# A change to a kernel

A Trainium2 kernel in raw Bass. Each change is traced through the code before it is run; then its result is given, and at the end why.

## The inputs

From the reference program:

~~~python
kernel_name = 'mk_adj_ffn_d1_adj_r2_495cfe'
_drawn_inputs = setup_inputs
def setup_inputs(seed: int=0):
    np.random.seed(seed)
    _w = jnp.asarray
    def _rec_inputs():
        import jax
        import jax.numpy as jnp
        _gk = jax.random.key(seed)
        x = 4.136e-05 + 0.9999 * jax.random.normal(jax.random.fold_in(_gk, 1), (2048, 256), jnp.float32)
        _a = jax.random.bernoulli(jax.random.fold_in(_gk, 2), 0.00195312, (2048, 2048))
        _a = jnp.logical_or(_a, jnp.swapaxes(_a, -1, -2))
        _af = _a.astype(jnp.float32)
        adj = _af
        return (x, adj)
    x, adj = _rec_inputs()
    def _L0_gnn_setup():
        import jax, jax.numpy as jnp
        import numpy as np
        N = 8192
        D_IN = 256
        D_OUT = 256
        AVG_DEG = 32.0
        key = jax.random.key(seed)
        k1, k2, k3, k4 = jax.random.split(key, 4)
        p = AVG_DEG / N
        adjacency = (jax.random.uniform(k1, (N, N)) < p).astype(jnp.float32)
        adjacency = jnp.maximum(adjacency, adjacency.T)
        node_degree = jnp.sum(adjacency, axis=1, keepdims=True) + 1.0
        x = jax.random.normal(k2, (N, D_IN), dtype=jnp.float32)
        W = jax.random.normal(k3, (D_IN, D_OUT), dtype=jnp.float32) * (1.0 / np.sqrt(D_IN))
        b = jax.random.normal(k4, (D_OUT,), dtype=jnp.float32) * 0.01
        return {'x': x, 'adjacency': adjacency, 'node_degree': node_degree, 'W': W, 'b': b}
    _L0_gnn_all = _L0_gnn_setup()
    _L0_gnn_in = {k: v for k, v in _L0_gnn_all.items() if k in ('W', 'b')}
    del _L0_gnn_all
    def _L0_ffn_setup():
        import jax, jax.numpy as jnp
        import numpy as np
        E = 8
        K = 1
        D = 256
        I = 1024
        B, T = (2, 1024)
        key = jax.random.key(seed)
        ks = jax.random.split(key, 7)
        s = 0.02
        x = jax.random.normal(ks[0], (B, T, D), jnp.float32)
        gate_w = jax.random.normal(ks[1], (E, D), jnp.float32) * s
        w1 = jax.random.normal(ks[2], (E, I, D), jnp.float32) * s
        w2 = jax.random.normal(ks[3], (E, D, I), jnp.float32) * s
        w3 = jax.random.normal(ks[4], (E, I, D), jnp.float32) * s
        sw1 = jax.random.normal(ks[5], (I, D), jnp.float32) * s
        sw2 = jax.random.normal(ks[6], (D, I), jnp.float32) * s
        return {'x': x, 'gate_w': gate_w, 'w1': w1, 'w2': w2, 'w3': w3, 'sw1': sw1, 'sw2': sw2}
    _L0_ffn_all = _L0_ffn_setup()
    _L0_ffn_in = {k: v for k, v in _L0_ffn_all.items() if k in ('gate_w', 'w1', 'w2', 'w3', 'sw1', 'sw2')}
    del _L0_ffn_all
    return {'x': x, 'adj': adj, 'L0_gnn_W': _L0_gnn_in['W'], 'L0_gnn_b': _L0_gnn_in['b'], 'L0_ffn_gate_w': _L0_ffn_in['gate_w'], 'L0_ffn_w1': _L0_ffn_in['w1'], 'L0_ffn_w2': _L0_ffn_in['w2'], 'L0_ffn_w3': _L0_ffn_in['w3'], 'L0_ffn_sw1': _L0_ffn_in['sw1'], 'L0_ffn_sw2': _L0_ffn_in['sw2']}
def setup_inputs(seed=0):
    import zlib
    import numpy as np
    out = dict(_drawn_inputs(seed))
    spreads = {}
    factors = {'L0_gnn_b': 8.0}
    for name, (base, spread) in spreads.items():
        noise = np.random.default_rng([zlib.crc32(name.encode()), seed]).standard_normal(out[name].shape)
        drawn = base * np.exp(spread * noise) if base else spread * noise
        out[name] = jnp.asarray(drawn.astype(out[name].dtype))
    for name, factor in factors.items():
        out[name] = (out[name] * factor).astype(out[name].dtype)
    return out
~~~

## The kernel

This version passes the check below. Parts that the changes do not touch are left out, as marked.

~~~python
from contextlib import ExitStack
import concourse.bass as bass
from concourse import mybir
F32 = mybir.dt.float32
F32R = mybir.dt.float32r
BF16 = mybir.dt.bfloat16
I32 = mybir.dt.int32
U32 = mybir.dt.uint32
ALU = mybir.AluOpType
ACT = mybir.ActivationFunctionType
AX_X = mybir.AxisListType.X
P = 128
BANK = 512
EPS = 1e-5
def gnn_moe(nc, x_in, adj_t, w_in, b_in, gate_t, experts, sw1_t, sw2_t, out):
    N, D = x_in.shape
    E = gate_t.shape[1]
    I = sw1_t.shape[1]
    NT = N // P
    KD = D // P
    NI = I // P
    QT = BANK // P
    NQ = NT // QT
    CJ = 2
    NC = NT // CJ
    RAW = 4
    TURN = NT - 4
    AR = 4
    HALF = 2 * P
    NB = 2 * NQ * NI
    STEPS = NT + E - 1
    WCOL = experts.shape[2]
    W2AT = 2 * KD * I
    EC = 12
    ECW = WCOL // EC
    ER = 4
    EP = [0, W2AT // 4, W2AT, WCOL]
    EUP = W2AT // ECW
    IH = I // BANK
    assert KD == 2 and IH == 2 and NT == NQ * QT and RAW % 2 == 0 and NC % RAW == 0
    ROW = D + 2
    REGION = N + P
    SPARE = E * REGION
    sorted_x = nc.dram_tensor("sorted_x", (SPARE + P, ROW), F32, kind="Internal").ap()
    XR = 4
# ... lines 46 to 48 left out
    def place(name, shape, dtype, at=None):
        n = size[dtype]
        for k in shape[1:]:
            n *= k
        n = (n + 31) // 32 * 32
        where = top if at is None else at
        t = nc.alloc_sbuf_tensor_at(name, shape, dtype, offset=where[0])
        where[0] += n
        assert where[0] <= nc.sbuf_usable_end, (name, where[0])
        return t
    resid = place("resid", [P, NT, D], F32)
    y_at = [top[0]]
    rows = place("rows", [P, NT, ROW], F32)
    norm = rows[:, :, 0:D]
# ... lines 63 to 73 left out
    ident = place("ident", [P, P], F32)
    ident_r = place("ident_r", [P, P], F32R)
    ones = place("ones", [P, P], BF16)
    before = place("before", [P, P], BF16)
# ... lines 78 to 83 left out
    upto = place("upto", [P, E, E], F32)
    eps = place("eps", [P, 1], F32)
    stats = place("stats", [P, QT, 6], F32)
    mv = place("mv", [P, QT, 2], F32)
    rstd = place("rstd", [P, QT], F32)
    std = place("std", [P, QT], F32)
    deg = place("deg", [P, QT], F32)
    dinv2 = place("dinv2", [P, QT], F32)
    logit = place("logit", [P, NT, E], F32)
    top1 = place("top1", [P, QT], F32)
    choice = place("choice", [P, QT], F32)
    hot = place("hot", [P, QT, E], F32)
    hot_b = place("hot_b", [P, NT, E], BF16)
# ... lines 97 to 140 left out
    bias = place("bias", [P, D], F32, front)
# ... lines 142 to 147 left out
    LAST = (NQ - 2) * 2 * NI
    EARLY_RANKS_AT, STD_AT, THIRD_RANKS_AT, XF_AT, GATE_AT, RANKS_AT = 9, 8, 9, 10, 13, 16
    LATE_TANH_AT = 16
    DVE_AT = 26
    EARLY, MORE = 4, 8
    FIRST_ROWS = 3
    STORE_FROM = 3 * EC + ER
    with ExitStack() as ctx:
        bank = [ctx.enter_context(nc.psum_tensor(f"bank{i}", [P, BANK], F32)) for i in range(8)]
        def acc(q, it):
            return bank[(4 if q % 2 else 0) + it]
        def other(q):
            return 0 if q % 2 else 4
        def xf_bank(q, b):
            return bank[other(q + 1) + b]
        def gate_bank(q):
            return bank[4 if q == NQ - 1 else other(q + 1) + 2]
        def logit_in(q):
            return bank[(4, 0, 7, 5)[q]][:, 0:QT * 2 * E]
        def rank_in(q, first, n):
            at = QT * 2 * E + first
            return bank[(4, 0, 7, 5)[q]][:, at:at + n]
        def degree_in(q):
            return bank[other(q) + (3 if q > 0 else 1)][:, 0:QT]
        def up_bank(m):
            stage = min(m // (2 * NI), NQ - 2)
            return bank[(4 if m >= (2 * NQ - 1) * NI else other(stage + 1)) + m % 2]
        def shared_bank(hq, k):
            if hq % 2:
                return acc(min(hq // 2 + 1, NQ - 1), 2 + k)
            return bank[other(min(hq // 2, NQ - 2) + 1) + 2 + k]
        def sem(name):
            return ctx.enter_context(nc.semaphore(name))
        x_loaded = [sem(f"x_loaded{g}") for g in range(NQ)]
        bias_loaded = sem("bias_loaded")
        w_loaded = sem("w_loaded")
        shared_loaded = sem("shared_loaded")
        gate_loaded = sem("gate_loaded")
        adj_loaded = [sem(f"adj_loaded{r}") for r in range(RAW)]
        consts = sem("consts")
        pool_self = sem("pool_self")
        dve_consts = sem("dve_consts")
        split_hi = sem("split_hi")
        split_lo = sem("split_lo")
        sw_hi_ok = sem("sw_hi_ok")
        sw_lo_ok = sem("sw_lo_ok")
        dve_self = sem("dve_self")
        var_ready = sem("var_ready")
        std_ready = sem("std_ready")
        ln_ready = sem("ln_ready")
        xnT_ps = sem("xnT_ps")
        xnT_hi_ok = sem("xnT_hi_ok")
        xnT_lo_ok = sem("xnT_lo_ok")
        z_ps = sem("z_ps")
        z_hi_ok = sem("z_hi_ok")
        z_ok = sem("z_ok")
        z_copied = sem("z_copied")
        bias_added = sem("bias_added")
# ... lines 206 to 257 left out
        def two_tiles(xfT, q, b):
            return xfT[:, q % 2, :, b * HALF:(b + 1) * HALF].rearrange("p k (t n) -> p t k n", t=2)
        def raw_at(e, c):
            slot = c % ER if isinstance(e, int) and e < 2 else c
            return slot, eraw[:, slot, :] if slot < ER else eraw_more[:, slot - ER, :]
        def raws_loaded(e, c):
            if isinstance(e, int) and e < 2:
                return (e * (EC // ER) + (c // ER + 1)) * 16
            return e * 16 + ((2 * (EC // ER) - 1) * 16 if c < ER else -16)
        def shared_piece(i, sw1, sw2):
            if i < 4:
                return sw1[:, i // 2, (i % 2) * BANK:(i % 2 + 1) * BANK]
            return sw2[:, 2 * (i - 4):2 * (i - 3)]
        def piece_bank(i):
            at = bank[2 + i % 2][:, :]
            return at if i < 4 else at.rearrange("p (a n) -> p a n", a=2)
        def xsT_in(s):
            if isinstance(s, int) and s == 0:
                return bank[1][:, 0:D]
            if isinstance(s, int) and s == 1:
                return bank[5][:, HALF:HALF + D]
            return bank[7][:, 0:D]
        block = ctx.enter_context(nc.Block())
        @block.sync
        def _(sp):
            def rows_of_x(g):
                sp.dma_start(resid[:, g * QT:(g + 1) * QT, :],
                             x_in[g * QT * P:(g + 1) * QT * P, :].rearrange("(t p) d -> p t d", p=P)
                             ).then_inc(x_loaded[g], 16)
            def chunk(q, c, n):
                if n is not None:
                    sp.wait_ge(adj_lo_ok, (n - RAW + 1) * CJ)
                    sp.wait_ge(adj_counted, (n - RAW + 1) * CJ)
                src = adj_t[c * CJ * P:(c + 1) * CJ * P, bass.ds(q * BANK, BANK)]
                sp.dma_start(araw[:, c % RAW, :, :], src.rearrange("(j p) i -> p j i", p=P)
                             ).then_inc(adj_loaded[c % RAW], 16)
            rows_of_x(0)
            for c in range(NC):
                if c + 1 < NQ:
                    rows_of_x(c + 1)
                chunk(0, c, c if c >= RAW else None)
            with sp.Fori(1, NQ) as q:
                for c in range(NC):
                    chunk(q, c, q * NC + c)
            def rows_of_out(first, last):
                sp.dma_start(out[first * P:last * P, :].rearrange("(t p) d -> p t d", p=P), resid[:, first:last, :]
                             ).then_inc(x2_stored, 16)
            sp.wait_ge(sh_free, NT // 2)
            rows_of_out(0, NT // 2)
            for e in range(E):
                for c in range(EC):
                    n = e * EC + c
                    if n == MORE:
                        sp.wait_ge(counted, 1)
                        for a in range(E):
                            row = sp.value_load(fill_row[0:1, a:a + 1], min_val=0, max_val=SPARE - P)
                            sp.dma_start(sorted_x[bass.ds(row, P), :], pad_row[:]).then_inc(filled, 16)
                    slot, to = raw_at(e, c)
                    if e == 2 and c == ER:
                        sp.wait_ge(sh_used, NB)
                    if e > 2:
                        sp.wait_ge(elo_ok, n - EC + 1)
                    elif n >= ER and slot < ER:
                        sp.wait_ge(elo_ok, n - ER + 1)
                    sp.dma_start(to, experts[e, :, c * ECW:(c + 1) * ECW]).then_inc(eraw_loaded[slot], 16)
                    if n == EC + 1:
                        sp.wait_ge(routed, 1)
                        sp.wait_ge(scattered, 16 * NT)
                        sp.wait_ge(filled, 16 * (E + 1))
                    if EC + 1 <= n < EC + 1 + FIRST_ROWS:
                        for i in range(n - EC - 1, n - EC):
                            row = sp.value_load(step_row[0:1, i:i + 1], min_val=0, max_val=SPARE)
                            sp.dma_start(xs[:, i, :], sorted_x[bass.ds(row, P), :]).then_inc(xs_loaded[i], 16)
                    if n == STORE_FROM:
                        sp.wait_ge(sh_free, 2 * 2 * NQ)
                    if STORE_FROM <= n < STORE_FROM + 3 * NT and (n - STORE_FROM) % 6 == 0:
                        t = NT // 2 + (n - STORE_FROM) // 6
                        rows_of_out(t, t + 1)
            sp.wait_ge(out_stored, 16 * STEPS)
        @block.gpsimd
        def _(pool):
            selfs = [0]
            def then_wait(ins):
                selfs[0] += 1
                ins.then_inc(pool_self, 1)
                pool.wait_ge(pool_self, selfs[0])
# ... lines 344 to 354 left out
            pool.affine_select(out=upto[:], in_=upto[:], compare_op=ALU.is_ge, fill=0.0, base=0,
                               pattern=[[1, E], [-1, E]], channel_multiplier=0).then_inc(consts, 1)
            pool.iota(e_less[:], pattern=[[0, NT], [1, E]], base=-E, channel_multiplier=0,
                      allow_small_or_imprecise_dtypes=True).then_inc(consts, 1)
            pool.iota(k128[:], pattern=[[0, E], [P, NT]], base=0, channel_multiplier=0,
                      allow_small_or_imprecise_dtypes=True).then_inc(consts, 1)
            pool.iota(s_iota[:], pattern=[[1, STEPS], [0, E]], base=0, channel_multiplier=0,
                      allow_small_or_imprecise_dtypes=True).then_inc(consts, 1)
            for start_of in (first_row, rank_base):
                pool.iota(start_of[:], pattern=[[REGION, E]], base=0, channel_multiplier=0,
                          allow_small_or_imprecise_dtypes=True).then_inc(consts, 1)
            pool.iota(step_at[:], pattern=[[P, STEPS]], base=0, channel_multiplier=0,
                      allow_small_or_imprecise_dtypes=True).then_inc(consts, 1)
            def adj_lows(q, first, last):
                for j in range(first, last):
                    adj_low(j % (RAW * CJ), q * NT + j)
            def adj_low(u, n):
                pool.wait_ge(adj_hi_ok, n + 1)
                pool.tensor_tensor(a_lo[:, u % AR, :], araw[:, u // CJ, u % CJ, :],
                                   a_hi[:, u % AR, :].bitcast(F32), ALU.subtract).then_inc(adj_lo_ok, 1)
            def first_lows():
                pool.wait_ge(bias_loaded, 16)
                for t in range(NT):
                    adj_low(t % (RAW * CJ), t)
                    pool.wait_ge(z_copied, t + 1)
                    pool.tensor_tensor(norm[:, t, :], norm[:, t, :], bias[:], ALU.add).then_inc(bias_added, 1)
            def shared_lows(first, n):
                if n == 0:
                    return
                def one(u, m):
                    pool.wait_ge(sh_hi, m + 1)
                    pool.tensor_tensor(gel_lo[:, u, :], gel[:, u, :], gel_hi[:, u, :].bitcast(F32),
                                       ALU.subtract).then_inc(sh_lo, 1)
                if n == 2:
                    for u in range(2):
                        one(u, first + u)
                else:
                    with pool.Fori(0, n // 2) as m:
                        for u in range(2):
                            one(u, m * 2 + (first + u))
            def expert_high(e, slot, h, loaded=ehi_loaded):
                src = experts[bass.ds(e, 1), :, :].rearrange("a p n -> (a p) n")
                pool.dma_start(ering[:, slot, 0, EP[h]:EP[h + 1]], src[:, EP[h]:EP[h + 1]]
                               ).then_inc(loaded[h], 16)
            def end_of(e):
                return pool.value_load(end_i[0:1, bass.ds(e, 1)], min_val=1, max_val=STEPS + 1)
# ... lines 401 to 475 left out
            for s in range(STEPS):
                pool.wait_ge(token_ok, s + 1)
                pool.wait_ge(y_ok, s + 1)
                pool.indirect_dma_start(out=out, out_offset=bass.IndirectOffsetOnAxis(ap=row_token[:, s:s + 1], axis=0),
                                        in_=y_rows[:, s, :], in_offset=None, bounds_check=NT * P - 1,
                                        oob_is_err=False, compute_op=ALU.add).then_inc(out_stored, 16)
        @block.scalar
        def _(act):
            act.dma_start(w_raw[:], w_in.rearrange("(k p) n -> p k n", p=P)).then_inc(w_loaded, 16)
            act.dma_start(bias[:], b_in.rearrange("(a d) -> a d", a=1).partition_broadcast(P)
                          ).then_inc(bias_loaded, 16)
            def load_table(function):
                act.activation(table_use[:], eps[:], function)
            def stds(k):
                act.wait_ge(var_ready, QT * (k + 1))
                act.activation(std[:], mv[:, :, 1], ACT.Sqrt, bias=eps[:, 0:1]).then_inc(std_ready, 1)
            def xn_high(t):
                act.wait_ge(xnT_ps, t + 1)
                if t >= 2:
                    act.wait_ge(z_ps, t - 1)
                act.activation(xnT_hi[:, t % 2], bank[4 + t % 2][:, 0:D].rearrange("p (k n) -> p k n", k=KD),
                               ACT.Copy).then_inc(xnT_hi_ok, 1)
            def z_high(t):
                act.wait_ge(z_ps, t + 1)
                act.activation(zz[:, t, 0, :], bank[6 + t % 2][:, 0:D], ACT.Copy).then_inc(z_hi_ok, 1)
                act.activation(norm[:, t, :], bank[6 + t % 2][:, 0:D], ACT.Copy).then_inc(z_copied, 1)
            def adj_high(u, loads, used):
                act.wait_ge(adj_loaded[u // CJ], loads * 16)
                if used is not None:
                    act.wait_ge(agg_tile, used)
                act.activation(a_hi[:, u % AR, :], araw[:, u // CJ, u % CJ, :], ACT.Copy).then_inc(adj_hi_ok, 1)
            act.wait_ge(dve_consts, 1)
            load_table(ACT.Sqrt)
            stds(0)
            act.wait_ge(consts, 1)
            act.activation(ident_r[:], ident[:], ACT.Copy).then_inc(split_hi, 1)
            act.wait_ge(w_loaded, 16)
            act.activation(w_hi[:], w_raw[:], ACT.Copy).then_inc(split_hi, 1)
            xn_high(0)
            LATER = (6, 9)
            for t in range(NT):
                if t % QT == 2 and t // QT + 1 < NQ:
                    stds(t // QT + 1)
                if t + 1 < NT:
                    xn_high(t + 1)
                adj_high(t % (RAW * CJ), t // (RAW * CJ) + 1, t - AR + 1 if t >= AR else None)
                z_high(t)
                if t == LATER[0]:
                    act.dma_start(gate_raw[:], gate_t.rearrange("(k p) n -> p k n", p=P)).then_inc(gate_loaded, 16)
                    act.dma_start(sw1_raw[:], sw1_t.rearrange("(k p) n -> p k n", p=P)).then_inc(shared_loaded, 16)
                elif t == LATER[1]:
                    act.dma_start(sw2_raw[:], sw2_t.rearrange("(k p) n -> p k n", p=P)).then_inc(shared_loaded, 16)
            def adj_highs(q, first, last):
                for j in range(first, last):
                    n = q * NT + j
                    adj_high(n % (RAW * CJ), n // (RAW * CJ) + 1, n - AR + 1)
            def copy_sums(q):
                act.wait_ge(agg_sum, q + 1)
                for it in range(QT):
                    act.activation(agg[:, it, :], acc(q, it)[:, 0:D], ACT.Copy).then_inc(agg_copied, 1)
            def tanh_of_z(q):
                act.wait_ge(z_top_ok, q + 1)
                act.activation(weight[:, 1, :], weight[:, 0, :], ACT.Tanh, scale=0.5).then_inc(tanh_ok, 1)
            def xfT_highs(q):
                for b in range(2):
                    act.wait_ge(xfT_ps, 2 * q + b + 1)
                    act.activation(two_tiles(xfT_hi, q, b),
                                   xf_bank(q, b)[:, :].rearrange("p (t k n) -> p t k n", t=2, k=KD),
                                   ACT.Copy).then_inc(xfT_hi_ok, 1)
            def shared_blocks(first, n):
                def one(u, m, early):
                    act.wait_ge(sh_ps, m + 1)
                    if not early:
                        act.wait_ge(sh_lo, m - 1)
                    act.activation(gel[:, u, :], up_bank(first + u)[:, 0:HALF], ACT.Gelu).then_inc(sh_gelu, 1)
                    act.wait_ge(sh_gelu, m + 1)
                    if not early:
                        act.wait_ge(sh_used, m - 1)
                    act.activation(gel_hi[:, u, :], gel[:, u, :], ACT.Copy).then_inc(sh_hi, 1)
                skip = 2 if first == 0 else 0
                for m in range(skip):
# ... lines 557 to 564 left out
            def split_gate():
                act.wait_ge(gate_loaded, 16)
                act.activation(gate_r[:, :, 0:E], gate_raw[:], ACT.Copy).then_inc(split_hi, 1)
            def shared_piece_high(i):
                if i == 0:
                    act.wait_ge(shared_loaded, 32)
                    act.wait_ge(agg_free, QT)
                if i >= 2:
                    act.wait_ge(sw_lo_ok, i - 1)
                raw = shared_piece(i, sw1_raw, sw2_raw)
                act.activation(piece_bank(i), raw, ACT.Copy)
                act.activation(shared_piece(i, sw1_hi, sw2_r[:, :, 0, :]), raw, ACT.Copy).then_inc(sw_hi_ok, 1)
            adj_highs(1, 0, AR)
            copy_sums(0)
            for q in range(1, NQ):
                if q == 1:
                    split_gate()
                for j in range(AR, TURN):
                    adj_highs(q, j, j + 1)
                    if q == 1:
                        shared_piece_high(j - AR)
                    if j == AR + 3:
                        stds(NQ + q - 1)
                adj_highs(q, TURN, TURN + AR - 1)
                xfT_highs(q - 1)
                adj_highs(q, TURN + AR - 1, NT)
                copy_sums(q)
                load_table(ACT.Gelu)
                if q == 1:
                    act.wait_ge(consts, 2)
                    act.dma_start(sorted_x[SPARE:SPARE + P, :], pad_row[:]).then_inc(filled, 16)
                if q < NQ - 1:
                    shared_blocks((q - 1) * 2 * NI, NI)
                    tanh_of_z(q - 1)
# ... lines 599 to 610 left out
            def load_rows(s, u):
                row = act.value_load(step_row[0:1, bass.ds(s, 1)], min_val=0, max_val=SPARE)
                act.dma_start(xs[:, u, :], sorted_x[bass.ds(row, P), :]).then_inc(xs_loaded[u], 16)
            def rows_high(n):
                act.wait_ge(xsT_ps, n)
                act.activation(xsT_hi[:], xsT_in(n - 1).rearrange("p (k n) -> p k n", k=KD), ACT.Copy
                               ).then_inc(xsT_hi_ok, 1)
            def silus(s):
                for h in range(IH):
                    act.wait_ge(up_ps, s * IH + (h + 1))
                    act.activation(sil[:, h * BANK:(h + 1) * BANK], bank[h][:, :], ACT.Silu).then_inc(silu_ok, 1)
            def y_copy(s):
                act.wait_ge(steps_done, s + 2)
                act.activation(y_rows[:, bass.ds(s, 1), :].rearrange("p a d -> p (a d)"), bank[6][:, 0:D],
                               ACT.Copy).then_inc(y_copied, 1)
# ... lines 626 to 654 left out
        def _(dve):
            selfs = [0]
            def chained(ins):
                selfs[0] += 1
                ins.then_inc(dve_self, 1)
            def settle():
                dve.wait_ge(dve_self, selfs[0])
            dve.memset(eps[:], EPS).then_inc(dve_consts, 1)
            def statistics(tiles_of, first, last):
                for i in range(first, last):
                    chained(dve.bn_stats(stats[:, i, :], resid[:, tiles_of[i], :]))
            def aggregates():
                settle()
                for i in range(QT):
                    dve.bn_aggr(mv[:, i, :], stats[:, i, :]).then_inc(var_ready, 1)
            def variances(tiles_of):
                statistics(tiles_of, 0, QT)
                aggregates()
            def normalize(k, tiles_of, first=0, last=QT):
                if first == 0:
                    dve.wait_ge(std_ready, k + 1)
                    chained(dve.reciprocal(rstd[:], std[:]))
                    settle()
                for i, t in list(enumerate(tiles_of))[first:last]:
                    dve.tensor_scalar(norm[:, t, :], resid[:, t, :], mv[:, i, 0:1], rstd[:, i:i + 1],
                                      ALU.subtract, ALU.mult).then_inc(ln_ready, 1)
            def group(q):
                return range(q * QT, (q + 1) * QT)
            def xn_low(t):
                dve.wait_ge(xnT_hi_ok, t + 1)
                dve.tensor_tensor(xnT_lo[:, t % 2], bank[4 + t % 2][:, 0:D].rearrange("p (k n) -> p k n", k=KD),
                                  xnT_hi[:, t % 2].bitcast(F32), ALU.subtract).then_inc(xnT_lo_ok, 1)
            def z_low(t):
                dve.wait_ge(z_hi_ok, t + 1)
                dve.wait_ge(z_copied, t + 1)
                dve.tensor_tensor(zz[:, t, 1, :], bank[6 + t % 2][:, 0:D], zz[:, t, 0, :].bitcast(F32),
                                  ALU.subtract).then_inc(z_ok, 1)
            def count_chunk(q, r, loads, n, first):
                dve.wait_ge(adj_loaded[r], loads * 16)
                into = count[:, q % 2, :, :]
                if first:
                    dve.tensor_scalar(into, araw[:, r, :, :], 0.0, None, ALU.not_equal).then_inc(adj_counted, CJ)
                else:
                    dve.wait_ge(adj_counted, n * CJ)
                    dve.scalar_tensor_tensor(into, araw[:, r, :, :], 0.0, into, ALU.not_equal, ALU.add
                                             ).then_inc(adj_counted, CJ)
            dve.wait_ge(x_loaded[0], 16)
            variances(group(0))
            normalize(0, group(0))
            dve.wait_ge(w_loaded, 16)
            dve.wait_ge(split_hi, 2)
            dve.tensor_tensor(w_lo[:], w_raw[:], w_hi[:].bitcast(F32), ALU.subtract).then_inc(split_lo, 1)
            xn_low(0)
            for t in range(NT):
                if t + 1 < NT:
                    xn_low(t + 1)
                g, i = t // QT + 1, t % QT
                if g < NQ and i == 0:
                    dve.wait_ge(x_loaded[g], 16)
                    dve.wait_ge(ln_ready, g * QT)
                if g < NQ and i < 2:
                    statistics(group(g), 2 * i, 2 * i + 2)
                elif g < NQ:
                    normalize(g, group(g), 2 * (i - 2), 2 * (i - 1))
                z_low(t)
                if g < NQ and i == 1:
                    aggregates()
                if t % CJ == CJ - 1:
                    c = t // CJ
                    count_chunk(0, c % RAW, c // RAW + 1, c, c == 0)
            def split_gate():
                dve.wait_ge(split_hi, 3)
                dve.tensor_tensor(gate_r[:, :, E:2 * E], gate_raw[:], gate_r[:, :, 0:E].bitcast(F32),
                                  ALU.subtract).then_inc(split_lo, 1)
            def shared_pieces(first, last):
                for i in range(first, last):
                    dve.wait_ge(sw_hi_ok, i + 1)
                    dve.tensor_tensor(shared_piece(i, sw1_lo, sw2_r[:, :, 1, :]), piece_bank(i),
                                      shared_piece(i, sw1_hi, sw2_r[:, :, 0, :]).bitcast(F32),
                                      ALU.subtract).then_inc(sw_lo_ok, 1)
            def count_chunks(q, first, last):
                for c in range(first, last):
                    n = q * NC + c
                    count_chunk(q, c % RAW, n // RAW + 1, n, c == 0)
            def inverse_degree(q):
                dve.wait_ge(deg_ps, q + 1)
                chained(dve.tensor_scalar(deg[:], degree_in(q), 1.0, None, ALU.max))
                settle()
                dve.reciprocal(dinv2[:], deg[:]).then_inc(dinv_ok, 1)
            def first_products(q):
                dve.wait_ge(dinv_ok, q + 1)
# ... lines 746 to 768 left out
            def copy_gate(q):
                dve.wait_ge(gate_ps, q + 1)
                dve.tensor_copy(gate_out[0:2 * E, :], gate_bank(q)[0:2 * E, :]).then_inc(gate_copied, 1)
            def logits(q):
                def part(w):
                    return logit_in(q).rearrange("p (t n) -> p t n", t=QT)[:, :, w * E:(w + 1) * E]
# ... lines 775 to 788 left out
            def step(ins):
                chained(ins)
                settle()
            def over_e(ap):
                return ap.rearrange("p (t a) -> p t a", a=1).to_broadcast([P, QT, E])
            def per_e(ap, n):
                return ap.rearrange("p (a e) -> p a e", a=1).to_broadcast([P, n, E])
# ... lines 796 to 826 left out
            finish_gnn(0)
            dve.wait_ge(consts, 11)
            for q in range(1, NQ):
                count_chunks(q, 1 if q == 1 else 0, 2)
                if q > 1:
                    dve.wait_ge(ln_ready, NT + (q - 1) * QT)
                variances(group(q - 1))
                count_chunks(q, 2, 3)
                if q == 1:
                    split_gate()
                    shared_pieces(0, 2)
                count_chunks(q, 3, RAW)
                normalize(NQ + q - 1, group(q - 1))
                if q == 1:
                    shared_pieces(2, 4)
                count_chunks(q, RAW, RAW + 1)
                if q == 1:
                    shared_pieces(4, 6)
                count_chunks(q, RAW + 1, NC - 2)
                if q == 1:
# ... lines 847 to 853 left out
                if q == NQ - 1:
                    dve.wait_ge(ln_ready, NT + q * QT)
                    variances(group(q))
                logits(q - 1)
# ... lines 858 to 935 left out
            def y_add(s):
                dve.wait_ge(y_copied, s + 1)
                y = y_rows[:, bass.ds(s, 1), :].rearrange("p a d -> p (a d)")
                dve.tensor_tensor(y, bank[6][:, D:2 * D], y, ALU.add).then_inc(y_ok, 1)
# ... lines 940 to 956 left out
        def _(pe):
            def transposes(into, source):
                for k in range(KD):
                    ins = pe.transpose(into[:, k * P:(k + 1) * P], source[:, k * P:(k + 1) * P], ident[:])
                return ins
            def keep_clock_up(n):
                for _ in range(n):
                    pe.transpose(bank[0][:, 0:P], ident[:], ident[:])
            def xn_transpose(t):
                pe.wait_ge(ln_ready, t + 1)
                if t >= 2:
                    pe.wait_ge(xnT_lo_ok, t - 1)
                transposes(bank[4 + t % 2], norm[:, t, :]).then_inc(xnT_ps, 1)
            def z_tile(t):
                pe.wait_ge(xnT_lo_ok, t + 1)
                if t >= 2:
                    pe.wait_ge(z_ok, t - 1)
                    pe.wait_ge(z_copied, t - 1)
                n = 0
                for k in range(KD):
                    for a, w in ((xnT_hi, w_hi), (xnT_lo, w_hi), (xnT_hi, w_lo)):
                        ins = pe.matmul(bank[6 + t % 2][:, 0:D], a[:, t % 2, k, :], w[:, k, :],
                                        start=n == 0, stop=n == 3 * KD - 1)
                        n += 1
                ins.then_inc(z_ps, 1)
            def agg_part(q, j, s, n, first=False):
                pe.wait_ge(adj_lo_ok, n + 1)
                zt = zz[:, bass.ds(j, 1), :, :].rearrange("p a h d -> p (a h d)")
                for it in range(QT):
                    if first and q == 1 and it == 1:
                        pe.wait_ge(dinv_ok, 1)
                    if first and q >= 2 and it == 0:
                        pe.wait_ge(agg_free, (q - 1) * QT)
                    if first and q >= 2 and it == 2:
                        pe.wait_ge(sh_free, (2 * (q - 2) + 1) * 2)
                    pe.matmul(acc(q, it)[:, :], a_hi[:, s, it * P:(it + 1) * P], zt,
                              start=first, stop=False)
                    ins = pe.matmul(acc(q, it)[:, 0:D], a_lo[:, s, it * P:(it + 1) * P], zt[:, 0:D],
                                    start=False, stop=False)
                ins.then_inc(agg_tile, 1)
            def agg_end(q):
                for it in range(QT):
                    ins = pe.matmul(acc(q, it)[:, :], ident_r[:], zz[:, q * QT + it, :, :].rearrange("p h d -> p (h d)"),
                                    start=False, stop=True)
                ins.then_inc(agg_sum, 1)
            def degrees(q):
                pe.wait_ge(adj_counted, (q + 1) * NT)
                for it in range(QT):
                    for j in range(CJ):
                        ins = pe.matmul(degree_in(q)[:, it:it + 1], count[:, q % 2, j, it * P:(it + 1) * P],
                                        ones[:, 0:1], start=j == 0, stop=j == CJ - 1)
                ins.then_inc(deg_ps, 1)
            pe.wait_ge(consts, 4)
            keep_clock_up(20)
            xn_transpose(0)
            pe.wait_ge(split_lo, 1)
            for t in range(NT):
                if t + 1 < NT:
                    xn_transpose(t + 1)
                z_tile(t)
                if t >= 2:
                    pe.wait_ge(z_ok, t - 1)
                    agg_part(0, t - 2, (t - 2) % AR, t - 2, t == 2)
            for t in range(NT - 2, NT):
                pe.wait_ge(z_ok, t + 1)
                agg_part(0, t, t % AR, t)
            degrees(0)
            pe.wait_ge(z_copied, NT)
            agg_end(0)
            def agg_quarter(q):
                for u in range(AR):
                    agg_part(q, u, u, q * NT + u, u == 0)
                with pe.Fori(1, TURN // AR) as c:
                    for u in range(AR):
                        agg_part(q, c * AR + u, u, c * AR + (q * NT + u))
                xf_transposes(q - 1)
                for j in range(TURN, NT):
                    agg_part(q, j, j % AR, q * NT + j)
                agg_end(q)
            def xf_transposes(q):
                pe.wait_ge(agg_free, (q + 1) * QT)
                if 0 < q < NQ - 1:
                    pe.wait_ge(pos_ok, q)
                for it in range(QT):
                    t = q * QT + it
                    pe.wait_ge(ln_ready, NT + t + 1)
                    ins = transposes(xf_bank(q, it // 2)[:, (it % 2) * D:(it % 2 + 1) * D], norm[:, t, :])
                    if it % 2:
                        ins.then_inc(xfT_ps, 1)
# ... lines 1046 to 1116 left out
            def rows_transpose(s, u, loads):
                pe.wait_ge(xs_loaded[u], loads * 16)
                transposes(xsT_in(s), xs[:, u, 0:D]).then_inc(xsT_ps, 1)
# ... lines 1120 to 1182 left out
            def one_step(s, u, loads):
# ... lines 1184 to 1188 left out
                else:
                    pe.transpose(bank[7][:, 0:P], ident[:], ident[:]).then_inc(xsT_ps, 1)
                down(s - 1)
                hid_transposes(s)
# ... lines 1193 to 1198 left out
def kernel(x, adj, L0_gnn_W, L0_gnn_b, L0_ffn_gate_w, L0_ffn_w1, L0_ffn_w2, L0_ffn_w3, L0_ffn_sw1, L0_ffn_sw2):
# ... lines 1200 to 1202 left out
    def by_rows(w):
        e, r, n = w.shape
        return w.reshape(e, r // P, P, n).transpose(0, 2, 1, 3).reshape(e, P, -1)
    w1 = by_rows(np.asarray(L0_ffn_w1).transpose(0, 2, 1))
    w3 = by_rows(np.asarray(L0_ffn_w3).transpose(0, 2, 1))
    w2 = by_rows(np.asarray(L0_ffn_w2).transpose(0, 2, 1))
    arrays = {
        "x": np.asarray(x),
        "adj_t": np.asarray(adj).T,
        "gnn_w": np.asarray(L0_gnn_W),
        "gnn_b": np.asarray(L0_gnn_b),
        "gate_t": np.asarray(L0_ffn_gate_w).T,
        "experts": np.concatenate([w1, w3, w2], axis=2),
        "sw1_t": np.asarray(L0_ffn_sw1).T,
# ... lines 1217 to 1220 left out
    args = [nc.dram_tensor(k, v.shape, mybir.dt.from_np(v.dtype), kind="ExternalInput").ap()
            for k, v in arrays.items()]
    out = nc.dram_tensor("out", np.asarray(x).shape, F32, kind="ExternalOutput").ap()
# ... lines 1224 to 1227 left out
~~~

## The check

Each version is built for the chip and then run in the instruction-level simulator with its race detector on. The run must end, and the outputs must be finite and agree with the reference within bounds. A version can fail by a data race, a semaphore race, a deadlock, NaN or inf, wrong values, a read of memory that it has not written, or a refusal by the build. The simulator fills memory that was never written with NaN and refuses most reads of bytes that still belong to an earlier tile.

## Change 1, to the kernel above

~~~diff
--- before.py
+++ after.py
@@ -13,7 +13,7 @@
 BANK = 512
 EPS = 1e-5
 def gnn_moe(nc, x_in, adj_t, w_in, b_in, gate_t, experts, sw1_t, sw2_t, out):
-    N, D = x_in.shape
+    N, D = out.shape
     E = gate_t.shape[1]
     I = sw1_t.shape[1]
     NT = N // P
@@ -87,6 +87,7 @@
     mv = place("mv", [P, QT, 2], F32)
     rstd = place("rstd", [P, QT], F32)
     std = place("std", [P, QT], F32)
+    shift = place("shift", [P, QT], F32)
     deg = place("deg", [P, QT], F32)
     dinv2 = place("dinv2", [P, QT], F32)
     logit = place("logit", [P, NT, E], F32)
@@ -178,6 +179,7 @@
             return bank[other(min(hq // 2, NQ - 2) + 1) + 2 + k]
         def sem(name):
             return ctx.enter_context(nc.semaphore(name))
+        x_first = sem("x_first")
         x_loaded = [sem(f"x_loaded{g}") for g in range(NQ)]
         bias_loaded = sem("bias_loaded")
         w_loaded = sem("w_loaded")
@@ -194,6 +196,7 @@
         dve_self = sem("dve_self")
         var_ready = sem("var_ready")
         std_ready = sem("std_ready")
+        scale_ready = sem("scale_ready")
         ln_ready = sem("ln_ready")
         xnT_ps = sem("xnT_ps")
         xnT_hi_ok = sem("xnT_hi_ok")
@@ -269,7 +272,7 @@
                 return sw1[:, i // 2, (i % 2) * BANK:(i % 2 + 1) * BANK]
             return sw2[:, 2 * (i - 4):2 * (i - 3)]
         def piece_bank(i):
-            at = bank[2 + i % 2][:, :]
+            at = bank[(2, 3, 0, 1, 2, 3, 2, 3)[i]][:, :]
             return at if i < 4 else at.rearrange("p (a n) -> p a n", a=2)
         def xsT_in(s):
             if isinstance(s, int) and s == 0:
@@ -280,10 +283,8 @@
         block = ctx.enter_context(nc.Block())
         @block.sync
         def _(sp):
-            def rows_of_x(g):
-                sp.dma_start(resid[:, g * QT:(g + 1) * QT, :],
-                             x_in[g * QT * P:(g + 1) * QT * P, :].rearrange("(t p) d -> p t d", p=P)
-                             ).then_inc(x_loaded[g], 16)
+            def rows_of_x(first, last, loaded):
+                sp.dma_start(resid[:, first:last, :], x_in[:, first:last, :]).then_inc(loaded, 16)
             def chunk(q, c, n):
                 if n is not None:
                     sp.wait_ge(adj_lo_ok, (n - RAW + 1) * CJ)
@@ -291,11 +292,12 @@
                 src = adj_t[c * CJ * P:(c + 1) * CJ * P, bass.ds(q * BANK, BANK)]
                 sp.dma_start(araw[:, c % RAW, :, :], src.rearrange("(j p) i -> p j i", p=P)
                              ).then_inc(adj_loaded[c % RAW], 16)
-            rows_of_x(0)
+            rows_of_x(0, 1, x_first)
+            rows_of_x(1, QT, x_loaded[0])
             for c in range(NC):
+                chunk(0, c, c if c >= RAW else None)
                 if c + 1 < NQ:
-                    rows_of_x(c + 1)
-                chunk(0, c, c if c >= RAW else None)
+                    rows_of_x((c + 1) * QT, (c + 2) * QT, x_loaded[c + 1])
             with sp.Fori(1, NQ) as q:
                 for c in range(NC):
                     chunk(q, c, q * NC + c)
@@ -373,11 +375,8 @@
                 pool.tensor_tensor(a_lo[:, u % AR, :], araw[:, u // CJ, u % CJ, :],
                                    a_hi[:, u % AR, :].bitcast(F32), ALU.subtract).then_inc(adj_lo_ok, 1)
             def first_lows():
-                pool.wait_ge(bias_loaded, 16)
                 for t in range(NT):
                     adj_low(t % (RAW * CJ), t)
-                    pool.wait_ge(z_copied, t + 1)
-                    pool.tensor_tensor(norm[:, t, :], norm[:, t, :], bias[:], ALU.add).then_inc(bias_added, 1)
             def shared_lows(first, n):
                 if n == 0:
                     return
@@ -486,9 +485,14 @@
                           ).then_inc(bias_loaded, 16)
             def load_table(function):
                 act.activation(table_use[:], eps[:], function)
-            def stds(k):
-                act.wait_ge(var_ready, QT * (k + 1))
-                act.activation(std[:], mv[:, :, 1], ACT.Sqrt, bias=eps[:, 0:1]).then_inc(std_ready, 1)
+            def stds(k, first=0, last=QT):
+                act.wait_ge(var_ready, QT * k + last)
+                act.activation(std[:, first:last], mv[:, first:last, 1], ACT.Sqrt, bias=eps[:, 0:1]
+                               ).then_inc(std_ready, 1)
+            def scaled_rows(t):
+                act.wait_ge(scale_ready, t // QT)
+                act.activation(norm[:, t, :], resid[:, t, :], ACT.Identity, bias=shift[:, t % QT:t % QT + 1],
+                               scale=rstd[:, t % QT:t % QT + 1]).then_inc(ln_ready, 1)
             def xn_high(t):
                 act.wait_ge(xnT_ps, t + 1)
                 if t >= 2:
@@ -498,7 +502,8 @@
             def z_high(t):
                 act.wait_ge(z_ps, t + 1)
                 act.activation(zz[:, t, 0, :], bank[6 + t % 2][:, 0:D], ACT.Copy).then_inc(z_hi_ok, 1)
-                act.activation(norm[:, t, :], bank[6 + t % 2][:, 0:D], ACT.Copy).then_inc(z_copied, 1)
+                if t >= QT:
+                    act.activation(norm[:, t, :], bank[6 + t % 2][:, 0:D], ACT.Copy).then_inc(z_copied, 1)
             def adj_high(u, loads, used):
                 act.wait_ge(adj_loaded[u // CJ], loads * 16)
                 if used is not None:
@@ -506,20 +511,24 @@
                 act.activation(a_hi[:, u % AR, :], araw[:, u // CJ, u % CJ, :], ACT.Copy).then_inc(adj_hi_ok, 1)
             act.wait_ge(dve_consts, 1)
             load_table(ACT.Sqrt)
-            stds(0)
-            act.wait_ge(consts, 1)
-            act.activation(ident_r[:], ident[:], ACT.Copy).then_inc(split_hi, 1)
+            stds(0, 0, 1)
             act.wait_ge(w_loaded, 16)
             act.activation(w_hi[:], w_raw[:], ACT.Copy).then_inc(split_hi, 1)
             xn_high(0)
+            stds(0, 1, QT)
+            act.wait_ge(consts, 1)
+            act.activation(ident_r[:], ident[:], ACT.Copy).then_inc(split_hi, 1)
+            xn_high(1)
             LATER = (6, 9)
             for t in range(NT):
-                if t % QT == 2 and t // QT + 1 < NQ:
+                if QT <= t + 3 < NT:
+                    scaled_rows(t + 3)
+                z_high(t)
+                if t + 2 < NT:
+                    xn_high(t + 2)
+                adj_high(t % (RAW * CJ), t // (RAW * CJ) + 1, t - AR + 1 if t >= AR else None)
+                if t % QT == 0 and t // QT + 1 < NQ:
                     stds(t // QT + 1)
-                if t + 1 < NT:
-                    xn_high(t + 1)
-                adj_high(t % (RAW * CJ), t // (RAW * CJ) + 1, t - AR + 1 if t >= AR else None)
-                z_high(t)
                 if t == LATER[0]:
                     act.dma_start(gate_raw[:], gate_t.rearrange("(k p) n -> p k n", p=P)).then_inc(gate_loaded, 16)
                     act.dma_start(sw1_raw[:], sw1_t.rearrange("(k p) n -> p k n", p=P)).then_inc(shared_loaded, 16)
@@ -569,8 +578,8 @@
                 if i == 0:
                     act.wait_ge(shared_loaded, 32)
                     act.wait_ge(agg_free, QT)
-                if i >= 2:
-                    act.wait_ge(sw_lo_ok, i - 1)
+                if i >= 4:
+                    act.wait_ge(sw_lo_ok, i - (3 if i < 6 else 1))
                 raw = shared_piece(i, sw1_raw, sw2_raw)
                 act.activation(piece_bank(i), raw, ACT.Copy)
                 act.activation(shared_piece(i, sw1_hi, sw2_r[:, :, 0, :]), raw, ACT.Copy).then_inc(sw_hi_ok, 1)
@@ -579,17 +588,16 @@
             for q in range(1, NQ):
                 if q == 1:
                     split_gate()
-                for j in range(AR, TURN):
+                for j in range(AR, NT - 1):
                     adj_highs(q, j, j + 1)
-                    if q == 1:
-                        shared_piece_high(j - AR)
+                    if q == 1 and AR + 2 <= j < AR + 10:
+                        shared_piece_high(j - AR - 2)
                     if j == AR + 3:
                         stds(NQ + q - 1)
-                adj_highs(q, TURN, TURN + AR - 1)
                 xfT_highs(q - 1)
                 adj_highs(q, TURN + AR - 1, NT)
+                load_table(ACT.Gelu)
                 copy_sums(q)
-                load_table(ACT.Gelu)
                 if q == 1:
                     act.wait_ge(consts, 2)
                     act.dma_start(sorted_x[SPARE:SPARE + P, :], pad_row[:]).then_inc(filled, 16)
@@ -663,21 +671,27 @@
             def statistics(tiles_of, first, last):
                 for i in range(first, last):
                     chained(dve.bn_stats(stats[:, i, :], resid[:, tiles_of[i], :]))
-            def aggregates():
+            def aggregates(first=0, last=QT):
                 settle()
-                for i in range(QT):
+                for i in range(first, last):
                     dve.bn_aggr(mv[:, i, :], stats[:, i, :]).then_inc(var_ready, 1)
             def variances(tiles_of):
                 statistics(tiles_of, 0, QT)
                 aggregates()
             def normalize(k, tiles_of, first=0, last=QT):
-                if first == 0:
-                    dve.wait_ge(std_ready, k + 1)
-                    chained(dve.reciprocal(rstd[:], std[:]))
-                    settle()
+                dve.wait_ge(std_ready, k + 2 if k > 0 else 1 if first == 0 else 2)
+                chained(dve.reciprocal(rstd[:, first:last], std[:, first:last]))
+                settle()
                 for i, t in list(enumerate(tiles_of))[first:last]:
                     dve.tensor_scalar(norm[:, t, :], resid[:, t, :], mv[:, i, 0:1], rstd[:, i:i + 1],
                                       ALU.subtract, ALU.mult).then_inc(ln_ready, 1)
+            def scales(g):
+                dve.wait_ge(std_ready, g + 2)
+                dve.wait_ge(ln_ready, g * QT)
+                chained(dve.reciprocal(rstd[:], std[:]))
+                settle()
+                dve.scalar_tensor_tensor(shift[:], mv[:, :, 0], -1.0, rstd[:], ALU.mult, ALU.mult
+                                         ).then_inc(scale_ready, 1)
             def group(q):
                 return range(q * QT, (q + 1) * QT)
             def xn_low(t):
@@ -686,9 +700,19 @@
                                   xnT_hi[:, t % 2].bitcast(F32), ALU.subtract).then_inc(xnT_lo_ok, 1)
             def z_low(t):
                 dve.wait_ge(z_hi_ok, t + 1)
-                dve.wait_ge(z_copied, t + 1)
+                if t >= QT:
+                    dve.wait_ge(z_copied, t + 1 - QT)
                 dve.tensor_tensor(zz[:, t, 1, :], bank[6 + t % 2][:, 0:D], zz[:, t, 0, :].bitcast(F32),
                                   ALU.subtract).then_inc(z_ok, 1)
+                if t == 0:
+                    dve.wait_ge(bias_loaded, 16)
+                if t < QT:
+                    dve.tensor_tensor(norm[:, t, :], bank[6 + t % 2][:, 0:D], bias[:], ALU.add
+                                      ).then_inc(bias_added, 1)
+            def add_bias(q):
+                dve.wait_ge(z_copied, q * QT)
+                for t in group(q):
+                    dve.tensor_tensor(norm[:, t, :], norm[:, t, :], bias[:], ALU.add).then_inc(bias_added, 1)
             def count_chunk(q, r, loads, n, first):
                 dve.wait_ge(adj_loaded[r], loads * 16)
                 into = count[:, q % 2, :, :]
@@ -698,27 +722,34 @@
                     dve.wait_ge(adj_counted, n * CJ)
                     dve.scalar_tensor_tensor(into, araw[:, r, :, :], 0.0, into, ALU.not_equal, ALU.add
                                              ).then_inc(adj_counted, CJ)
-            dve.wait_ge(x_loaded[0], 16)
-            variances(group(0))
-            normalize(0, group(0))
+            dve.wait_ge(x_first, 16)
+            statistics(group(0), 0, 1)
+            aggregates(0, 1)
+            normalize(0, group(0), 0, 1)
             dve.wait_ge(w_loaded, 16)
-            dve.wait_ge(split_hi, 2)
+            dve.wait_ge(split_hi, 1)
             dve.tensor_tensor(w_lo[:], w_raw[:], w_hi[:].bitcast(F32), ALU.subtract).then_inc(split_lo, 1)
             xn_low(0)
+            dve.wait_ge(x_loaded[0], 16)
+            statistics(group(0), 1, QT)
+            aggregates(1, QT)
+            normalize(0, group(0), 1, QT)
+            xn_low(1)
             for t in range(NT):
-                if t + 1 < NT:
-                    xn_low(t + 1)
                 g, i = t // QT + 1, t % QT
-                if g < NQ and i == 0:
-                    dve.wait_ge(x_loaded[g], 16)
-                    dve.wait_ge(ln_ready, g * QT)
-                if g < NQ and i < 2:
-                    statistics(group(g), 2 * i, 2 * i + 2)
-                elif g < NQ:
-                    normalize(g, group(g), 2 * (i - 2), 2 * (i - 1))
                 z_low(t)
-                if g < NQ and i == 1:
+                if t + 2 < NT:
+                    xn_low(t + 2)
+                if i == 0 and g < NQ:
+                    if g == 1:
+                        dve.wait_ge(x_loaded[g], 16)
+                        dve.wait_ge(ln_ready, QT)
+                    statistics(group(g), 0 if g == 1 else 2, QT)
                     aggregates()
+                    scales(g)
+                elif i == QT - 1 and g + 1 < NQ:
+                    dve.wait_ge(x_loaded[g + 1], 16)
+                    statistics(group(g + 1), 0, 2)
                 if t % CJ == CJ - 1:
                     c = t // CJ
                     count_chunk(0, c % RAW, c // RAW + 1, c, c == 0)
@@ -837,6 +868,7 @@
                     shared_pieces(0, 2)
                 count_chunks(q, 3, RAW)
                 normalize(NQ + q - 1, group(q - 1))
+                add_bias(q)
                 if q == 1:
                     shared_pieces(2, 4)
                 count_chunks(q, RAW, RAW + 1)
@@ -971,7 +1003,10 @@
                 pe.wait_ge(xnT_lo_ok, t + 1)
                 if t >= 2:
                     pe.wait_ge(z_ok, t - 1)
-                    pe.wait_ge(z_copied, t - 1)
+                    if t - 2 < QT:
+                        pe.wait_ge(bias_added, t - 1)
+                    else:
+                        pe.wait_ge(z_copied, t - 1 - QT)
                 n = 0
                 for k in range(KD):
                     for a, w in ((xnT_hi, w_hi), (xnT_lo, w_hi), (xnT_hi, w_lo)):
@@ -1007,13 +1042,15 @@
                                         ones[:, 0:1], start=j == 0, stop=j == CJ - 1)
                 ins.then_inc(deg_ps, 1)
             pe.wait_ge(consts, 4)
-            keep_clock_up(20)
+            keep_clock_up(10)
             xn_transpose(0)
             pe.wait_ge(split_lo, 1)
             for t in range(NT):
-                if t + 1 < NT:
-                    xn_transpose(t + 1)
                 z_tile(t)
+                if t == 0:
+                    xn_transpose(1)
+                if t + 2 < NT:
+                    xn_transpose(t + 2)
                 if t >= 2:
                     pe.wait_ge(z_ok, t - 1)
                     agg_part(0, t - 2, (t - 2) % AR, t - 2, t == 2)
@@ -1021,7 +1058,7 @@
                 pe.wait_ge(z_ok, t + 1)
                 agg_part(0, t, t % AR, t)
             degrees(0)
-            pe.wait_ge(z_copied, NT)
+            pe.wait_ge(z_copied, NT - QT)
             agg_end(0)
             def agg_quarter(q):
                 for u in range(AR):
@@ -1035,7 +1072,9 @@
                 agg_end(q)
             def xf_transposes(q):
                 pe.wait_ge(agg_free, (q + 1) * QT)
-                if 0 < q < NQ - 1:
+                if q == 0:
+                    pe.wait_ge(sw_lo_ok, 4)
+                elif q < NQ - 1:
                     pe.wait_ge(pos_ok, q)
                 for it in range(QT):
                     t = q * QT + it
@@ -1207,7 +1246,7 @@
     w3 = by_rows(np.asarray(L0_ffn_w3).transpose(0, 2, 1))
     w2 = by_rows(np.asarray(L0_ffn_w2).transpose(0, 2, 1))
     arrays = {
-        "x": np.asarray(x),
+        "x": np.asarray(x).reshape(-1, P, x.shape[1]).transpose(1, 0, 2),
         "adj_t": np.asarray(adj).T,
         "gnn_w": np.asarray(L0_gnn_W),
         "gnn_b": np.asarray(L0_gnn_b),
~~~

### Trace

1. Hunks in order.
- `N, D` come from `out.shape`; `x` is passed as (P, NT, D), and `rows_of_x` slices `x_in[:, first:last, :]`.
- New SBUF `shift` [P, 4]; new semaphores `x_first`, `scale_ready`.
- `piece_bank` uses banks 2,3,0,1,2,3,2,3.
- SP loads tile 0 alone, then tiles 1..3, then the other groups after chunks 0..2.
- Pool drops the bias adds; DVE takes them (`z_low` for group 0, `add_bias(q)` later).
- ACT gets partial `stds`, `scaled_rows`, `z_copied` only for t >= 4, reordered start and loop, moved pieces and Gelu load.
- DVE gets partial `aggregates`/`normalize`, `scales`, and a reordered loop.
- PE reorders transposes, changes the bank-6/7 waits, and adds `sw_lo_ok` 4 before `xf_transposes(0)`.

2. Shapes. N=2048, D=256, NT=16, NQ=4, NC=8, TURN=12. `reshape(-1, P, 256).transpose(1, 0, 2)` puts row t*128+p at [p, t], the old layout of `resid`. Loads cover 0:1, 1:4, 4:8, 8:12, 12:16. DVE waits `x_first`, then `x_loaded[0]`; group 1 is waited for at t=0, group 2 at t=3, group 3 at t=7. Every tile is loaded before `bn_stats`. `shift` costs 32 bytes; the total cannot be formed from the visible lines.

3. Can the start deadlock? ACT: `stds(0,0,1)` needs `var_ready` 1, supplied by `aggregates(0,1)`. DVE `normalize(0,...,0,1)` needs `std_ready` 1. `w_hi` is now the first `split_hi`, so DVE's wait for 1 means `w_hi`. PE transposes tile 0, ACT `xn_high(0)`, DVE `xn_low(0)`, PE `z_tile(0)`. ACT then needs `var_ready` 4 for `stds(0,1,QT)`; DVE gets there after `xn_low(0)`, and normalizes on `std_ready` 2. PE `xn_transpose(1)` needs `ln_ready` 2, and ACT's `xn_high(1)` and DVE's `xn_low(1)` follow. The start runs through.

4. Is `ident_r` safe, with `split_lo` no longer covering it? Its reader is `agg_end`, after `z_ok` 16. ACT writes `ident_r` before `z_high(0)`; the Trainium skill's PSUM page calls the ScalarE queue strict FIFO, and `z_hi_ok` leads to `z_ok`. Closed.

5. Loop, t=0. ACT: `z_high(0)`, `xn_high(2)`, `adj_high(0)`, `stds(1)` needing `var_ready` 8. DVE: `z_low(0)`, bias add, `xn_low(2)`, statistics of group 1, aggregates to 8, `scales(1)` on `std_ready` 3 and `ln_ready` 4. ACT t=1 runs `scaled_rows(4)` on `scale_ready` 1.
Middle, t=4: `scaled_rows(7)`, `z_high(4)`, `xn_high(6)` (PE transposed tile 6 on `ln_ready` 7, produced at ACT t=3), then `stds(2)` on `var_ready` 12. DVE's `scales(2)` needs `ln_ready` 8, produced by tile 7 at ACT t=4 before `stds(2)`. At t=5 `scaled_rows(8)` needs `scale_ready` 2. At t=8 the same holds with 3, 12 and 16. Last: `scaled_rows(15)` at t=12; t=13..15 have none. No cycle.

6. Do `rstd`, `shift`, `mv` or `stats` get overwritten under a reader? `scales(g)` waits `ln_ready` g*4, so ACT's reads of the earlier group have finished. `mv` was read by `scales(1)`; at t=4 DVE's wait for `z_hi_ok` 5 follows ACT's wait on `scale_ready`, ordering the read before the new `bn_aggr`. `stats` 0 and 1 are rewritten at t=3, after DVE's wait on `std_ready` 3, which follows the previous aggregates. `settle()` orders the statistics before aggregation and the reciprocal before `shift`. Closed.

7. Is `ln_ready` a semaphore race, with two incrementing engines? DVE gives 4; ACT's fifth waits for `scale_ready`, itself behind `ln_ready` 4. DVE's later normalize waits for `std_ready` 6, made by ACT after its twelfth. Counts are separated.
`std_ready`: 2 from group 0, 3 from groups 1..3, then one each; for k=4 the wait k+2=6 matches. `stds(4)` waits `var_ready` 20 = 1+3+12+4.

8. Banks 6 and 7. For t<4 DVE reads twice, ending in `bias_added` t+1; PE tile t+2 waits exactly that (t=2: 1, t=5: 4). For t=6 PE waits `z_copied` 1, tile 4's copy, plus `z_ok`. DVE waits `z_copied` t-3 before reading, so ACT and DVE do not collide. `agg_end(0)` waits `z_copied` 12, the new total. Banks 4 and 5: `xn_transpose(t+2)` waits `xnT_lo_ok` t+1. `xn_high(t+2)` waits `z_ps` t+1 before rewriting its slot. Closed.

9. `norm`. Group 0 is overwritten by DVE after `z_hi_ok`, behind `z_ps`, behind the transposes that read it. Groups 1..3: ACT copies, then `add_bias(q)` waits `z_copied` 4q, precisely groups 1..q. `bias_added` becomes 4, 8, 12, 16. `first_products` and `finish_gnn` are partly left out, so their wait value is not visible; a per-quarter (q+1)*QT would fit the new order.

10. Lifetime of `bias`: `place("bias", [P, D], F32, front)` uses an offset other than `top`, so other buffers may share those bytes. It used to be dead after the first quarter; it is now read at q=3. What else sits in `front` is left out, so no overlap is shown. This stays a risk. The loaded value itself is ordered by DVE's `bias_loaded` 16.

11. Shared pieces. ACT does piece i at j=i+6, j=6..13. Piece 4 (bank 2) waits `sw_lo_ok` 1, 5 (bank 3) waits 2, 6 waits 5, 7 waits 6: each the prior user of its bank. Pieces 2 and 3 use banks 0 and 1, earlier `acc(0)`; piece 0 waits `agg_free` 4. `xf_bank(0, b)` is banks 0 and 1, and PE waits `sw_lo_ok` 4 before writing them.
Cycle? DVE's pieces 2 and 3 need `sw_hi_ok` 4, ACT at j=9, whose `adj_high` needs `agg_tile` 22 (q=1 tiles 0..5), before PE's new wait. Before that, DVE's normalize needs `stds(4)` at j=7, and pieces 0 and 1 come at j=6 and 7. j=14 needs `agg_tile` 27, also before the wait. `adj_highs(q, 4, 15)` plus 15 covers tiles 4 to 15 once. Chunk 7 of q=1 needs `adj_counted` 24, chunks through 3 of q=1, which DVE counts before normalize. No cycle.

12. Operands. `ACT.Identity` with [P,1] bias and scale is legal; the Trainium skill's ScalarE page gives scale and bias as per-partition pointers, and cheap functions as filler in every set, so moving the Gelu load before Copy is harmless. Algebra: x*rstd - mean*rstd equals the old normalization. DVE's bias add in `z_low` takes one PSUM tensor input and one SBUF input.

13. Removed Pool waits: `first_lows` no longer waits `z_copied`. `adj_low` still waits `adj_hi_ok`, behind `adj_loaded` and `agg_tile`. Later Pool code that might have leaned on it is left out.

14. Weighing: no printed line gives a race, cycle or miscount. The riskiest new access printed is the bank-0/1 reuse, closed by `pe.wait_ge(sw_lo_ok, 4)`. The long-lived `bias` is the main unseen hazard, which could give a race or a refused read. A pass is forecast.

Verdict before the run: it passes the check (chance of passing: 66 in 100).

### Result

The version passed the check. It also gave the right result on a Trainium2 chip.

## Why change 1 passed

A near version failed with a data race:

~~~text
PsumBankConflict: PSUM bank conflict (core 0): PE WRITE(bank0) and the earlier DVE READ(bank0) both use PSUM bank 0, partitions 0-31, and nothing orders them: the earlier instruction is DVE instruction #129 and engine PE is only synchronized with DVE instructions through #121.
Prior Instruction I-2542 : DVE TensorTensor wait:S[sw_hi_ok]>=3 out=[dt.float32r@sw1_lo_108_set+1024:[[2048, 128], [1, 512]]] in=[dt.float32@bank0_set:[[512, 128], [1, 512]], dt.float32@sw1_hi_107_set+1024:[[2048, 128], [1, 512]]] op=AluOpType.subtract  update:S[sw_lo_ok]++1
[cut]
~~~

From that version to this one:

~~~diff
--- before.py
+++ after.py
@@ -1073,5 +1073,7 @@
             def xf_transposes(q):
                 pe.wait_ge(agg_free, (q + 1) * QT)
-                if 0 < q < NQ - 1:
+                if q == 0:
+                    pe.wait_ge(sw_lo_ok, 4)
+                elif q < NQ - 1:
                     pe.wait_ge(pos_ok, q)
                 for it in range(QT):
~~~

The easiest place to break is banks 0 and 1. The new `piece_bank` puts pieces 2 and 3 there, and `xf_bank(0, b)` is `bank[other(1) + b]`, the same two banks. DVE reads them in `shared_pieces(2, 4)`; PE writes them in `xf_transposes(0)`.

PE's other waits there do not cover those reads. `agg_free` 4 comes before piece 0. The first transpose waits `ln_ready` 17, which `normalize(4, group(0))` supplies on its first tile. DVE issues the other 3 normalizations, 4 bias adds and only then piece 2. Counting 3 + 4 + 1 from #121 gives #129. That PE's #121 is this first normalization is likely, but the message does name #129: it waits `sw_hi_ok` 3, reads `bank0` and writes `sw1_lo`, so it is piece 2.

`pe.wait_ge(sw_lo_ok, 4)` closes it: four increments mean pieces 0 to 3 have been read, and each DVE read itself follows ACT's copy through `sw_hi_ok`. Without it, the near version fails. The deciding rule, that two engines' accesses to one PSUM bank and quadrant must be ordered, comes from the message and the Trainium skill's PSUM page. The wait makes no cycle, because DVE's pieces 0 to 3 need PE to have reached only `agg_tile` 22, which comes before PE's wait.

The trace in hindsight. The forecast was right. Step 11 decided it: it found the reuse of banks 0 and 1 and named the `sw_lo_ok` 4 wait, the very line whose absence failed in the near version, and step 14 ranked it riskiest. Its numbers recount correctly (22, 27 and 24). Steps 9, 10 and 13 rested on left-out lines: the wait in `first_products` or `finish_gnn`, what shares the `front` bytes with `bias`, and later Pool code. The passing check shows no fault of these kinds on the simulated run; the chip result was right as well.

To carry over. When scratch pieces move to other PSUM banks, list the next access by another engine to each new bank and check that it is ordered after the last reader of the scratch, not just after an earlier instruction on that reader's engine.
